# A change to a kernel

A Trainium2 kernel in Tile for eight cores. Each change is traced through the code before it is run; then its result is given, and at the end why.

## The inputs

From the reference program:

~~~python
kernel_name = 'mk_conv_attn_hybrid_d2_conv_nchw384_2a8d00'
~~~

The reference program's inputs, by name, type and shape, before any split over the cores:

~~~text
x: bfloat16 [8, 384, 32, 32]
L0_conv_qkv_w: bfloat16 [384, 1152]
L0_conv_qkv_b: bfloat16 [1152]
L0_conv_proj_w: bfloat16 [384, 384]
L0_conv_proj_b: bfloat16 [384]
L0_conv_mlp_w1: bfloat16 [2, 192]
L0_conv_mlp_b1: bfloat16 [192]
L0_conv_mlp_w2: bfloat16 [192, 8]
L0_conv_mlp_b2: bfloat16 [8]
L1_attn_qkv_w: bfloat16 [1152, 384]
L1_attn_proj_w: bfloat16 [384, 384]
L1_attn_proj_b: bfloat16 [384]
L1_ffn_W1: bfloat16 [1536, 384]
L1_ffn_b1: bfloat16 [1536]
L1_ffn_W2: bfloat16 [384, 1536]
L1_ffn_b2: bfloat16 [384]
~~~

## The kernel

This version passes the check below. Parts that the changes do not touch are left out, as marked.

~~~python
import math
from collections import deque
from contextlib import ExitStack
import numpy as np
import ml_dtypes
import concourse.bass as bass
import concourse.tile as tile
from concourse import mybir
from concourse.libnrt import PhysicalAddress
from concourse.replica_groups import get_dma_mask_from_physical, logical_to_physical_core_id
F32 = mybir.dt.float32
BF = mybir.dt.bfloat16
ALU = mybir.AluOpType
ACTF = mybir.ActivationFunctionType
AX = mybir.AxisListType
L = 128.0 - 1e-5
HOT = {(0, 1, 3), (1, 1, 2)}
BIG = 2.0**100
def input_shard_spec():
    return {"x": (("core_a", "core_b", "hbm"), None, None, None)}
def _consts():
    c = {}
    A = np.zeros((128, 3, 32), np.float32)
    AT = np.zeros((32, 3, 128), np.float32)
# ... lines 25 to 39 left out
    M = np.full((128, 2), BIG, np.float32)
# ... lines 41 to 49 left out
    for h in range(2):
        rows = slice(64 * h, 64 * h + 64)
        for t in range(4):
            i8[rows, t, 2 * t + h] = 1.0
# ... lines 54 to 57 left out
    g = np.zeros((2, 63, 64), np.float32)
    g[0] = np.arange(-31, 33)[None, :]
    g[1] = np.arange(-31, 32)[:, None]
    return c, b, g.reshape(2, 4032)
PE, ACT, DVE, POOL, SP = (
# ... lines 63 to 68 left out
OFF = dict(
    E=0, hid=32, xb=48, xg=54, xgr=150.25, grid=60, tabS=68, wqp=76.5, wq0=82.5, hold=32,
    w1n=132, wp1n=139, w1T=57.5, F1=48, F2=57, y1=66, t1b=66, tsq=72, xp=78,
    qT=90, kT=98, V0=106, O0=114, wp0n=122, OT0=126, t2=90, t2b=102, u=108, O1=114, tsq2=120,
    t1=132, V1=144, qk1=150.25, OT1=126, wp1T=162.25, AT=162.5, y2=132, res=144, rt2=150.25,
    GT1=0, f1n=6, f2n=15, GT2=24, ymx=26, ymn=27, gath=0,
)
def kernel(tc: tile.TileContext, ins: dict, outs: list) -> None:
    nc = tc.nc
    out = outs[0]
    V, S, P, T = nc.vector, nc.scalar, nc.gpsimd, nc.tensor
    es = ExitStack()
    AR = es.enter_context(tc.tile_pool(name="arena", bufs=1))
    K = es.enter_context(tc.tile_pool(name="keep", bufs=1))
    W = es.enter_context(tc.tile_pool(name="work", bufs=2))
    PT = es.enter_context(tc.tile_pool(name="pt", bufs=8))
    dram = es.enter_context(tc.tile_pool(name="dram", bufs=1, space=bass.MemoryType.DRAM))
    psS = es.enter_context(tc.tile_pool(name="psS", bufs=2, space=bass.MemoryType.PSUM))
    psA = es.enter_context(tc.tile_pool(name="psA", bufs=2, space=bass.MemoryType.PSUM))
    psM = es.enter_context(tc.tile_pool(name="psM", bufs=2, space=bass.MemoryType.PSUM))
    def big(nm, shape, dt):
        return AR.tile(shape, dt, name=nm, offset=int(OFF[nm] * 1024))
    def wf():
        return W.tile([128, 512], F32, name="wf", tag="wf", bufs=4)
    def wb():
        return W.tile([128, 512], BF, name="wb", tag="wb", bufs=8)
    def pm_():
        return psM.tile([128, 512], F32, name="pm")
    cf, cb, cg = _consts()
    def const(nm, arr, dt, eng):
        if dt == BF:
            arr = arr.astype(ml_dtypes.bfloat16)
        h = nc.inline_tensor(np.ascontiguousarray(arr))
        t = big(nm, list(arr.shape), dt) if nm in OFF else K.tile(list(arr.shape), dt, name="c_" + nm)
        eng.dma_start(out=t[:], in_=h[:, :])
        return t
    x = ins["x"].rearrange("o (t p) h w -> p (o t) (h w)", p=128)
    xb = big("xb", [128, 3, 1024], BF)
    for ct in range(3):
        nc.sync.dma_start(out=xb[:, ct, :], in_=x[:, ct, :])
    grid = const("grid", cg, BF, nc.scalar)
    w1m = K.tile([2, 192], BF, name="w1m")
    nc.scalar.dma_start(out=w1m[:], in_=ins["L0_conv_mlp_w1"][:, :])
    b1m = K.tile([128, 2], BF, name="b1m")
    b1v = ins["L0_conv_mlp_b1"].rearrange("(p o) -> p o", o=1)
    nc.scalar.dma_start(out=b1m[:, 0:1], in_=b1v[0:128, :])
    nc.scalar.dma_start(out=b1m[0:64, 1:2], in_=b1v[128:192, :])
    nc.scalar.dma_start(out=b1m[64:128, 1:2], in_=b1v[128:192, :])
    cA = const("A", cf["A"], F32, nc.scalar)
    cAT = const("AT", cf["AT"], F32, nc.scalar)
    wq0 = big("wq0", [128, 3, 1152], BF)
    for ct in range(3):
        nc.sync.dma_start(out=wq0[:, ct, :], in_=ins["L0_conv_qkv_w"].rearrange("(t p) o -> p t o", p=128)[:, ct, :])
    w2p = K.tile([128, 2, 32], BF, name="w2p")
    V.memset(w2p[:], 0.0)
    w2v = ins["L0_conv_mlp_w2"]
    nc.sync.dma_start(out=w2p[:, 0, 0:8], in_=w2v[0:128, :])
    nc.sync.dma_start(out=w2p[0:64, 1, 0:8], in_=w2v[128:192, :])
    nc.sync.dma_start(out=w2p[64:128, 1, 0:8], in_=w2v[128:192, :])
    b2m = K.tile([128, 1], BF, name="b2m")
    V.memset(b2m[:], 0.0)
    for g in range(4):
        nc.sync.dma_start(out=b2m[32 * g : 32 * g + 8, :], in_=ins["L0_conv_mlp_b2"].rearrange("(p o) -> p o", o=1))
    bq = K.tile([128, 8], BF, name="bq")
    V.memset(bq[:], 0.0)
    qkb = ins["L0_conv_qkv_b"]
    for h in range(2):
        nc.sync.dma_start(
            out=bq[64 * h : 64 * h + 48, :], in_=qkb[0:768].rearrange("(j h d) -> d h j", h=2, d=48)[:, h, :]
        )
    bv = K.tile([128, 3], BF, name="bv")
    nc.sync.dma_start(out=bv[:], in_=qkb[768:1152].rearrange("(t p) -> p t", p=128))
    cB = const("B", cb, BF, nc.sync)
    eye, cen = cB[:, 0:128], cB[:, 128:256]
    i8 = cB[:, 256:288].rearrange("p (t r) -> p t r", r=8)
    t8 = cB[:, 288:800].rearrange("p (t r) -> p t r", r=128)
    G1, G2 = cB[:, 800:860], cB[:, 860:875]
    wp0n = big("wp0n", [128, 3, 384], BF)
    nc.sync.dma_start(out=wp0n[:], in_=ins["L0_conv_proj_w"].rearrange("(t p) c -> p t c", p=128))
    bp0 = K.tile([128, 3], BF, name="bp0")
    nc.sync.dma_start(out=bp0[:], in_=ins["L0_conv_proj_b"].rearrange("(t p) -> p t", p=128))
    w1n = big("w1n", [128, 9, 384], BF)
    nc.sync.dma_start(out=w1n[:], in_=ins["L1_attn_qkv_w"].rearrange("(t p) c -> p t c", p=128))
    wp1n = big("wp1n", [128, 3, 384], BF)
    nc.sync.dma_start(out=wp1n[:], in_=ins["L1_attn_proj_w"].rearrange("(t p) c -> p t c", p=128))
    man = tc.manual_schedule(engines={PE, ACT, DVE, POOL})
    man.__enter__()
    st = K.tile([128, 3, 2, 6], F32, name="st")
    mv = K.tile([128, 3, 2], F32, name="mv")
    me = K.tile([128, 3, 2], F32, name="me")
    mhalf = K.tile([128, 4], F32, name="mhalf")
    P.memset(mhalf[:], -0.5)
    V1 = big("V1", [128, 8, 6, 65], BF)
    P.memset(V1[:, :, :, 64:65], 1.0)
    b1f = K.tile([128, 2], F32, name="b1f")
    P.tensor_copy(b1f[:], b1m[:])
    for ct in range(3):
        for hf in range(2):
            V.bn_stats(st[:, ct, hf, :], xb[:, ct, hf * 512 : hf * 512 + 512])
        V.bn_aggr(mv[:, ct, :], st[:, ct, :, :])
    V.tensor_copy(me[:, :, 0], mv[:, :, 0])
    V.tensor_tensor(me[:, :, 1], mv[:, :, 0], mv[:, :, 0], op=ALU.mult)
    V.tensor_tensor(me[:, :, 1], me[:, :, 1], mv[:, :, 1], op=ALU.add)
    hid = big("hid", [128, 6 * 1008], BF)
    def hidden(k):
        ps = psS.tile([128, 2, 512], F32, name="ps")
        for q in range(2):
            if k < 4:
                m0 = (2 * k + q) * 504
                T.matmul(ps[:, q, 0:504], w1m[:, 0:128], grid[:, m0 : m0 + 504], start=True, stop=True)
            else:
                for r in range(2):
                    m0 = r * 2016 + (2 * (k - 4) + q) * 504
                    T.matmul(
                        ps[64 * r : 64 * r + 64, q, 0:504], w1m[:, 128:192], grid[:, m0 : m0 + 504], start=True, stop=True
                    )
        S.activation(
            hid[:, k * 1008 : k * 1008 + 1008].rearrange("p (q n) -> p q n", q=2),
            ps[:, :, 0:504],
            ACTF.Gelu,
            bias=b1f[:, (0 if k < 4 else 1) : (1 if k < 4 else 2)],
            scale=1.0 / 31.0,
        )
    for k in range(3):
        hidden(k)
    pg = pm_()
    for ct in range(3):
        T.matmul(pg[0:32, 0:2], cA[:, ct * 32 : ct * 32 + 32], me[:, ct, :], start=ct == 0, stop=ct == 2)
    gs = K.tile([32, 2], F32, name="gs")
    gt = K.tile([32, 2], F32, name="gt")
    V.tensor_copy(gs[:], pg[0:32, 0:2])
    V.tensor_tensor(gt[:, 0:1], gs[:, 0:1], gs[:, 0:1], op=ALU.mult)
    V.tensor_tensor(gt[:, 0:1], gs[:, 1:2], gt[:, 0:1], op=ALU.subtract)
    V.tensor_scalar(gt[:, 0:1], gt[:, 0:1], 0.0, 1e-5, op0=ALU.max, op1=ALU.add)
    P.tensor_tensor(gt[:, 0:1], gt[:, 0:1], mhalf[0:32, 0:1], op=ALU.pow)
    V.scalar_tensor_tensor(gt[:, 1:2], gs[:, 0:1], -1.0, gt[:, 0:1], op0=ALU.mult, op1=ALU.mult)
    pg2 = pm_()
    for ct in range(3):
        T.matmul(pg2[:, 2 * ct : 2 * ct + 2], cAT[:, ct * 128 : ct * 128 + 128], gt[:], start=True, stop=True)
    sc = K.tile([128, 3, 2], F32, name="sc")
    V.tensor_copy(sc[:], pg2[:, 0:6].rearrange("p (t k) -> p t k", k=2))
    wqp = big("wqp", [128, 3, 8, 2, 64], BF)
    P.memset(wqp[:], 0.0)
    for ct in range(3):
        P.tensor_copy(wqp[:, ct, :, :, 0:48], wq0[:, ct, 0:768].rearrange("p (j h d) -> p j h d", h=2, d=48))
    bqf = K.tile([128, 8], F32, name="bqf")
    P.tensor_copy(bqf[:], bq[:])
    b2f = K.tile([128, 1], F32, name="b2f")
    P.tensor_copy(b2f[:], b2m[:])
    xg = big("xg", [128, 3, 1024], BF)
    xgr = big("xgr", [128, 3, 1024], BF)
    for ct in range(3):
        V.tensor_scalar(xg[:, ct, :], xb[:, ct, :], sc[:, ct, 0:1], sc[:, ct, 1:2], op0=ALU.mult, op1=ALU.add)
    for ct in range(3):
        V.tensor_scalar(
            xgr[:, ct, :].rearrange("p (y x) -> p y x", x=32),
            xb[:, ct, :].rearrange("p (y x) -> p y x", x=32)[:, :, ::-1],
            sc[:, ct, 0:1],
            sc[:, ct, 1:2],
            op0=ALU.mult,
            op1=ALU.add,
        )
    for k in range(3, 6):
        hidden(k)
    qT = big("qT", [128, 4, 1024], BF)
    kT = big("kT", [128, 4, 1024], BF)
    V0 = big("V0", [128, 8, 8, 49], BF)
    V.memset(V0[:, :, :, 48:49], 1.0)
    def l0_qk(j, hf, eng="v"):
        ps = pm_()
        for ct in range(3):
            T.matmul(
                ps[:],
                wqp[:, ct, j, :, :].rearrange("p h d -> p (h d)"),
                (xg if j < 4 else xgr)[:, ct, hf * 512 : hf * 512 + 512],
                start=ct == 0,
                stop=ct == 2,
            )
        if j < 4:
            dst = qT[:, j, :].rearrange("p (x y) -> p y x", y=32)[:, hf * 16 : hf * 16 + 16, :]
            V.tensor_scalar(dst, ps[:].rearrange("p (y x) -> p y x", x=32), bqf[:, j : j + 1], None, op0=ALU.add)
        else:
            V.tensor_scalar(kT[:, j - 4, hf * 512 : hf * 512 + 512], ps[:], bqf[:, j : j + 1], None, op0=ALU.add)
    def l0_v(kt):
        ps = pm_()
        for ct in range(3):
            T.matmul(
                ps[:, 0:384], xgr[:, ct, kt * 128 : kt * 128 + 128], wq0[:, ct, 768:1152], start=ct == 0, stop=ct == 2
            )
        V.tensor_copy(V0[:, kt, :, 0:48], ps[:, 0:384].rearrange("p (h d) -> p h d", d=48))
    l0_qk(0, 0)
    l0_qk(0, 1)
    l0_qk(4, 0)
    tabS = big("tabS", [128, 1008], BF)
    ps = psS.tile([128, 2, 512], F32, name="ps")
    for q in range(2):
        for g in range(4):
            m0 = (2 * g + q) * 504
            T.matmul(ps[32 * g : 32 * g + 32, q, 0:504], w2p[:, 0, :], hid[:, m0 : m0 + 504], start=True, stop=False)
        for g in range(4):
            r, c0 = g // 2, 4032 + ((2 * g + q) % 4) * 504
            rr = slice(64 * r, 64 * r + 64)
            T.matmul(ps[32 * g : 32 * g + 32, q, 0:504], w2p[rr, 1, :], hid[rr, c0 : c0 + 504], start=False, stop=True)
    S.preload_act_table_set("natural_log_exp_and_others")
    S.activation(tabS[:].rearrange("p (q n) -> p q n", q=2), ps[:, :, 0:504], ACTF.Exp, bias=b2f[:, 0:1])
    tab = dram.tile([8, 4032], BF, name="tab")
    for g in range(4):
        nc.sync.dma_start(out=tab[:, g * 1008 : g * 1008 + 1008], in_=tabS[32 * g : 32 * g + 8, :])
    E = big("E", [128, 8, 2048], BF)
    tap = tab[:]
    for h in range(8):
        for a in range(4):
            nc.sync.dma_start(
                out=E[32 * a : 32 * a + 32, h, 0:2044],
                in_=bass.AP(tap.tensor, tap.offset + h * 4032 + 3 - a, [[64, 32], [1, 2044]]),
            )
    E4 = E[:].rearrange("p h (x u) -> p h x u", u=64)
    cM = const("M", cf["M"], F32, nc.sync)
    vecs = K.tile([128, 24], BF, name="vecs")
    vecf = K.tile([128, 24], F32, name="vecf")
    nc.sync.dma_start(out=vecs[:, 0:3], in_=ins["L1_attn_proj_b"].rearrange("(t p) -> p t", p=128))
    nc.sync.dma_start(out=vecs[:, 3:15], in_=ins["L1_ffn_b1"].rearrange("(t p) -> p t", p=128))
    nc.sync.dma_start(out=vecs[:, 15:18], in_=ins["L1_ffn_b2"].rearrange("(t p) -> p t", p=128))
    bp1f, fb1f, fb2f = vecf[:, 0:3], vecf[:, 3:15], vecf[:, 15:18]
    ones = K.tile([128, 128], BF, name="ones")
    onesf = K.tile([1, 128], F32, name="onesf")
    eyef = K.tile([128, 128], F32, name="eyef")
    cb63 = K.tile([128, 1], F32, name="cb63")
    epst = K.tile([128, 1], F32, name="epst")
# ... lines 298 to 304 left out
    bp0f = K.tile([128, 3], F32, name="bp0f")
    def late_x():
        for ct in range(3):
            P.tensor_copy(
                xp[:, ct, :].rearrange("p (x y) -> p y x", y=32), xb[:, ct, :].rearrange("p (y x) -> p y x", x=32)
            )
        pb = pm_()
        for ct in range(3):
            for k in range(3):
                T.matmul(
                    pb[:, ct : ct + 1], wp0n[:, k, ct * 128 : ct * 128 + 128], bv[:, k : k + 1], start=k == 0, stop=k == 2
                )
        V.tensor_tensor(bp0f[:], pb[:, 0:3], bp0[:], op=ALU.add)
    w1T = big("w1T", [128, 3, 1152], BF)
    wp1T = big("wp1T", [128, 3, 384], BF)
    def l1_weights():
        rs = K.tile([128, 9], F32, name="w1rs")
        for j0 in range(0, 9, 3):
            def red(j0=j0):
                for j in range(j0, j0 + 3):
                    jk = wb()
                    S.activation(jk[:, 0:384], w1n[:, j, :], ACTF.Copy, scale=1.0 / 384, accum_out=rs[:, j : j + 1])
                for j in range(j0, j0 + 3):
                    P.tensor_scalar(w1n[:, j, :], w1n[:, j, :], rs[:, j : j + 1], 0.0, op0=ALU.subtract, op1=ALU.add)
            yield red
        for j0 in range(0, 9, 3):
            for ct in range(3):
                def tr(j0=j0, ct=ct):
                    ps = pm_()
                    for j in range(j0, j0 + 3):
                        T.matmul(
                            ps[:, (j - j0) * 128 : (j - j0) * 128 + 128],
                            w1n[:, j, ct * 128 : ct * 128 + 128],
                            cen if j < 6 else eye,
                            start=True,
                            stop=True,
                        )
                    V.tensor_copy(w1T[:, ct, j0 * 128 : j0 * 128 + 384], ps[:, 0:384])
                yield tr
        for ct in range(3):
            def trp(ct=ct):
                ps = pm_()
                for j in range(3):
                    T.matmul(
                        ps[:, j * 128 : j * 128 + 128], wp1n[:, j, ct * 128 : ct * 128 + 128], eye, start=True, stop=True
                    )
                V.tensor_copy(wp1T[:, ct, :], ps[:, 0:384])
# ... lines 352 to 361 left out
    class Block:
        def __init__(self, l, hf, p):
            self.l, self.hf, self.p = l, hf, p
            self.hs = slice(hf * 512, hf * 512 + 512)
            self.pt = {}
        def scores(self, kt, dst=None):
            k, q, o = (kT, qT, 0) if self.l == 0 else (qk1, qk1, 3)
            ps = psS.tile([128, 2, 512], F32, name="ps")
            for h in range(2):
                r = slice(64 * h, 64 * h + 64)
                T.matmul(
                    ps[:, h, :], k[r, o + self.p, kt * 128 : kt * 128 + 128], q[r, self.p, self.hs], start=True, stop=True
                )
            pt = PT.tile([128, 2, 512], BF, name="pt", tag="pt", bufs=8) if dst is None else dst
            S.activation(pt[:], ps[:], ACTF.Exp, scale=s0 if self.l == 0 else 0.125)
            self.pt[kt] = pt
        def emult(self, kt, eng):
            off = 28 - 4 * kt
            pt = self.pt[kt][:].rearrange("p h (x y) -> p h x y", y=32)
            eng.tensor_tensor(
                pt,
                pt,
                E4[:, 2 * self.p : 2 * self.p + 2, self.hf * 16 : self.hf * 16 + 16, off : off + 32],
                op=ALU.mult,
            )
        def pv(self, kt):
            pt = self.pt[kt]
            if kt == 0:
                n = 1 if self.l == 0 else 2
                self.acc = [psA.tile([128, 512], F32, name="acc") for r in range(n)]
            for h in range(2):
                for c in range(4):
                    if self.l == 0:
                        g = h * 4 + c
                        o, v = self.acc[0][:, g * 49 : g * 49 + 49], V0[:, kt, 2 * self.p + h, :]
                        first, last = g == 0, g == 7
                    else:
                        o, v = self.acc[h][:, c * 65 : c * 65 + 65], V1[:, kt, 2 * self.p + h, :]
                        first, last = c == 0, c == 3
                    T.matmul(
                        o, pt[:, h, c * 128 : c * 128 + 128], v, start=kt == 0 and first, stop=kt == 7 and last
                    )
        def finish(self):
            rc = W.tile([128, 8], F32, name="rc", bufs=3)
            if self.l == 0:
                a = self.acc[0][:, 0:392].rearrange("p (h c e) -> p h c e", h=2, e=49)
                V.reciprocal(rc[:], a[:, :, :, 48])
                V.tensor_tensor(
                    OT0[:, self.hf, :, self.p * 96 : self.p * 96 + 96].rearrange("p c (h d) -> p h c d", h=2),
                    a[:, :, :, 0:48],
                    rc[:].rearrange("p (h c) -> p h c", h=2).unsqueeze(3).to_broadcast([128, 2, 4, 48]),
                    op=ALU.mult,
                )
            else:
                for h in range(2):
                    a = self.acc[h][:, 0:260].rearrange("p (c e) -> p c e", e=65)
                    V.reciprocal(rc[:, 4 * h : 4 * h + 4], a[:, :, 64])
                    c0 = (2 * self.p + h) * 64
                    V.tensor_tensor(
                        OT1[:, self.hf, :, c0 : c0 + 64],
                        a[:, :, 0:64],
                        rc[:, 4 * h : 4 * h + 4].unsqueeze(2).to_broadcast([128, 4, 64]),
                        op=ALU.mult,
                    )
    def flip(l, hf, ct, eng="v"):
        OT, O = (OT0, O0) if l == 0 else (OT1, O1)
        ps = pm_()
        for c in range(4):
            T.matmul(
                ps[:, c * 128 : c * 128 + 128], OT[:, hf, c, ct * 128 : ct * 128 + 128], eye, start=True, stop=True
            )
        if eng == "v":
            V.tensor_copy(O[:, ct, hf * 512 : hf * 512 + 512], ps[:])
        else:
            S.activation(O[:, ct, hf * 512 : hf * 512 + 512], ps[:], ACTF.Copy)
    chain, back = deque(), []
    def drive(steps, pvs, post, rate):
        n, done, i = len(steps), 0, 0
        when = {}
        while i < n or done < len(pvs) or chain:
            if i < n:
                b, kt, dst = steps[i]
                b.scores(kt, dst)
                when[id(b), kt] = i
            for _ in range(2):
                if done < len(pvs):
                    b, kt, lag = pvs[done]
                    if (id(b), kt) in when and when[id(b), kt] + lag <= i:
                        b.pv(kt)
                        done += 1
                        if kt == 7:
                            b.finish()
                            key = (b.l, b.hf, b.p)
                            for f in post.get(key, []):
                                chain.append((i + (0 if key in HOT else 2), f))
            for _ in range(rate(i)):
                if chain and chain[0][0] <= i:
                    chain.popleft()[1]()
            live = [t for t in back if t[0] <= i]
            need = 0
            for j, t in enumerate(live):
                need = max(need, -(-(j + 1) // max(1, t[1] - i)))
            for t in live[:need]:
                t[2]()
                back.remove(t)
            if 1 <= i <= n and steps[i - 1][0].l == 0:
                b, kt, _ = steps[i - 1]
                b.emult(kt, P if i % 4 == 2 and i < 60 else V)
            i += 1
    def l0_proj(hf, ct):
        hs = slice(hf * 512, hf * 512 + 512)
        ps = pm_()
        for k in range(3):
            T.matmul(ps[:], wp0n[:, k, ct * 128 : ct * 128 + 128], O0[:, k, hs], start=k == 0, stop=k == 2)
        V.scalar_tensor_tensor(t1[:, ct, hs], ps[:], bp0f[:, ct : ct + 1], xp[:, ct, hs], op0=ALU.add, op1=ALU.add)
        if hf == 1:
            V.tensor_copy(t1b[:, ct, hs], t1[:, ct, hs])
        else:
            P.tensor_copy(t1b[:, ct, hs], t1[:, ct, hs])
        P.tensor_tensor(tsq[:, ct, hs], t1b[:, ct, hs], t1b[:, ct, hs], op=ALU.mult)
    def l1_qk(hf, js, fast):
        hs = slice(hf * 512, hf * 512 + 512)
        n = len(js)
        raws, sqs = [], []
        for j in js:
            def mm(j=j):
                ps = pm_()
                for ct in range(3):
                    T.matmul(ps[:], w1T[:, ct, j * 128 : j * 128 + 128], t1b[:, ct, hs], start=ct == 0, stop=ct == 2)
                raw, sq = wb(), wb()
                V.tensor_copy(raw[:], ps[:])
                if fast:
                    S.activation(sq[:], ps[:], ACTF.Square)
                else:
                    P.tensor_tensor(sq[:], raw[:], raw[:], op=ALU.mult)
                raws.append(raw)
                sqs.append(sq)
            yield mm
        r = W.tile([8, 512], BF, name="r8", bufs=2)
        def nrm():
            ps = pm_()
            for i in range(n):
                T.matmul(ps[0 : 2 * n, :], i8[:, i, 0 : 2 * n], sqs[i][:], start=i == 0, stop=i == n - 1)
            ln = W.tile([8, 512], F32, name="ln8", bufs=1)
            S.activation(ln[0 : 2 * n, :], ps[0 : 2 * n, :], ACTF.Ln)
            S.activation(r[0 : 2 * n, :], ln[0 : 2 * n, :], ACTF.Exp, bias=cb63[0 : 2 * n, 0:1], scale=-0.5)
        yield nrm
        for i, j in enumerate(js):
            def ap(i=i, j=j):
                bc = pm_()
                T.matmul(bc[:], t8[0 : 2 * n, i, :], r[0 : 2 * n, :], start=True, stop=True)
                V.tensor_tensor(qk1[:, j, hs], raws[i][:], bc[:], op=ALU.mult)
            yield ap
    def l1_v(hf):
        r1 = W.tile([128, 4], F32, name="r1", bufs=2)
        def stats():
            ps = pm_()
            for k in range(4):
                ks = slice((4 * hf + k) * 128, (4 * hf + k) * 128 + 128)
                for q, src in enumerate((t1b, tsq)):
                    for ct in range(3):
# ... lines 523 to 525 left out
            mm = W.tile([128, 4, 2], F32, name="mm")
            V.tensor_scalar(mm[:], ps[:, 0:8].rearrange("p (k q) -> p k q", q=2), 1.0 / 384, None, op0=ALU.mult)
            vr = W.tile([128, 4], F32, name="vr")
            V.tensor_tensor(vr[:], mm[:, :, 0], mm[:, :, 0], op=ALU.mult)
            V.tensor_tensor(vr[:], mm[:, :, 1], vr[:], op=ALU.subtract)
            V.tensor_scalar(vr[:], vr[:], 0.0, None, op0=ALU.max)
            S.activation(vr[:], vr[:], ACTF.Ln, bias=epst[:, 0:1])
            S.activation(r1[:], vr[:], ACTF.Exp, scale=-0.5)
        yield stats
        for k in range(4):
# ... lines 536 to 553 left out
            yield vk
    def mk(f, *a):
        return lambda: f(*a)
    t2 = big("t2", [128, 3, 1024], F32)
# ... lines 558 to 560 left out
    def l1_proj(hf, ct):
        hs = slice(hf * 512, hf * 512 + 512)
        ps = pm_()
        for p in range(3):
            T.matmul(ps[:], wp1T[:, p, ct * 128 : ct * 128 + 128], O1[:, p, hs], start=p == 0, stop=p == 2)
        V.scalar_tensor_tensor(t2[:, ct, hs], ps[:], bp1f[:, ct : ct + 1], t1[:, ct, hs], op0=ALU.add, op1=ALU.add)
        if hf == 0:
            P.tensor_copy(t2b[:, ct, hs], t2[:, ct, hs])
            P.tensor_tensor(tsq2[:, ct, hs], t2b[:, ct, hs], t2b[:, ct, hs], op=ALU.mult)
        else:
            S.activation(t2b[:, ct, hs], t2[:, ct, hs], ACTF.Copy)
            S.activation(tsq2[:, ct, hs], t2[:, ct, hs], ACTF.Square)
    def ln2(hf):
        hs = slice(hf * 512, hf * 512 + 512)
        mn, rr, vr = wf(), wf(), wf()
# ... lines 576 to 589 left out
        for ct in range(3):
            def b(ct=ct):
                df = wf()
                P.tensor_tensor(df[:], t2[:, ct, hs], mn[:], op=ALU.subtract)
                V.tensor_tensor(u[:, ct, hs], df[:], rr[:], op=ALU.mult)
# ... lines 595 to 597 left out
    def ffn_weights():
# ... lines 599 to 604 left out
        for (wn, nt, nf, fw, G, GT, mask, dst, cnt, nm) in (
            (f1n, 12, 384, 384, G1, cGT1, cM[:, 0:1], F1, 307 * 384, "1"),
            (f2n, 3, 1536, 512, G2, cGT2, cM[:, 1:2], F2, 76 * 1536, "2"),
        ):
            gm = K.tile([5, 1], F32, name="gm" + nm)
            mt = K.tile([128, nt], F32, name="mt" + nm)
# ... lines 611 to 629 left out
                def dif(k0=k0, step=step, wn=wn, mt=mt, nt=nt, mask=mask):
                    for k in range(k0, k0 + step):
                        P.tensor_scalar(
                            wn[:, k, :],
                            wn[:, k, :],
                            mask if k == nt - 1 else BIG,
                            mt[:, k : k + 1],
                            op0=ALU.mult,
                            op1=ALU.add,
                        )
                yield dif
            for k0 in range(0, nt, 4):
                kn = min(4, nt - k0)
                for c in range(nf // 128):
                    def tr(c=c, k0=k0, kn=kn, wn=wn, dst=dst):
                        ps = pm_()
                        for k in range(kn):
                            T.matmul(
                                ps[:, k * 128 : k * 128 + 128],
                                wn[:, k0 + k, c * 128 : c * 128 + 128],
                                eye,
                                start=True,
                                stop=True,
                            )
                        V.tensor_scalar(
                            dst[:, c, k0 * 128 : (k0 + kn) * 128],
                            ps[:, 0 : kn * 128],
                            1.0,
                            -1.0,
                            op0=ALU.min,
                            op1=ALU.max,
                        )
                    yield tr
    y1 = big("y1", [128, 12, 1024], BF)
    y1m = K.tile([128, 26], F32, name="y1m")
# ... lines 665 to 667 left out
    def ymset():
        P.memset(ymx[:], 0.0)
        P.memset(ymn[:], 0.0)
    def ffn1(hf, o):
        hs = slice(hf * 512, hf * 512 + 512)
        ps = pm_()
        for ct in range(3):
            T.matmul(ps[:], F1[:, ct, o * 128 : o * 128 + 128], u[:, ct, hs], start=ct == 0, stop=ct == 2)
        if hf == 0 or o % 4 == 3:
            V.tensor_scalar(
                y1[:, o, hs],
                ps[:],
                fb1f[:, o : o + 1],
                None,
                op0=ALU.add,
                op1=ALU.max,
                accum_out=y1m[:, 12 * hf + o : 12 * hf + o + 1],
            )
        else:
            S.activation(y1[:, o, hs], ps[:], ACTF.Identity, bias=fb1f[:, o : o + 1])
            V.tensor_tensor(ymx[:], ymx[:], y1[:, o, hs], op=ALU.max)
        V.tensor_tensor(ymn[:], ymn[:], y1[:, o, hs], op=ALU.min)
    back.append((0, 3, mk(l0_qk, 4, 1)))
    for kt in range(8):
        back.append((0, kt + 4, mk(l0_v, kt)))
    for p in range(1, 4):
        for j, hf in ((p, 0), (p + 4, 0), (p + 4, 1), (p, 1)):
            back.append((0, 8 * p + (4 if (j, hf) == (p + 4, 1) else 0), mk(l0_qk, j, hf)))
    back.append((0, 33, late_x))
    for f in l1_weights():
        back.append((6, 36, f))
    back.sort(key=lambda t: t[1])
    b0 = {(hf, p): Block(0, hf, p) for hf in range(2) for p in range(4)}
    b1 = {(hf, p): Block(1, hf, p) for hf in range(2) for p in range(3)}
    hold = big("hold", [128, 8, 2, 512], BF)
    steps = [(b0[hf, p], kt, None) for hf in range(2) for p in range(4) for kt in range(8)]
    for p in range(3):
        for kt in range(4):
            steps.append((b1[0, p], kt, None if p == 0 else hold[:, 4 * p - 4 + kt, :, :]))
    steps += [(b1[0, p], kt, None) for p in range(3) for kt in range(4, 8)]
    steps += [(b1[1, p], kt, None) for p in range(3) for kt in range(8)]
    pvs = [(b0[hf, p], kt, 2 if (hf, p) == (1, 3) and kt > 3 else 4) for hf in range(2) for p in range(4) for kt in range(8)]
    pvs += [(b1[hf, p], kt, 2) for hf in range(2) for p in range(3) for kt in range(8)]
    post = {
        (0, 0, 1): [mk(flip, 0, 0, 0)],
        (0, 0, 2): [mk(flip, 0, 0, 1)],
        (0, 0, 3): [mk(flip, 0, 0, 2)]
        + [mk(l0_proj, 0, ct) for ct in range(3)]
        + list(l1_qk(0, [0, 3], False))
        + list(l1_v(0))
        + list(l1_qk(0, [1, 4], False))
        + list(l1_qk(0, [2, 5], False)),
        (0, 1, 1): [mk(flip, 0, 1, 0)],
        (0, 1, 2): [mk(flip, 0, 1, 1)],
        (0, 1, 3): [mk(flip, 0, 1, 2)]
        + [mk(l0_proj, 1, ct) for ct in range(3)]
        + list(l1_qk(1, [3], True))
        + list(l1_qk(1, [4, 5], True))
        + list(l1_v(1)),
        (1, 0, 0): [mk(flip, 1, 0, 0)],
        (1, 0, 1): [mk(flip, 1, 0, 1)],
        (1, 0, 2): [mk(flip, 1, 0, 2)]
        + [mk(l1_proj, 0, ct) for ct in range(3)]
        + list(ln2(0))
        + [mk(ffn1, 0, o) for o in range(12)],
        (1, 1, 0): [mk(flip, 1, 1, 0)],
        (1, 1, 1): [mk(flip, 1, 1, 1)],
        (1, 1, 2): [mk(flip, 1, 1, 2, "s")]
        + [mk(l1_proj, 1, ct) for ct in range(3)]
        + list(ln2(1))
        + [mk(ffn1, 1, o) for o in range(12)],
    }
    for f in l1_qk(1, [0, 1, 2], False):
        back.append((74, 87, f))
    back.append((74, 80, ymset))
    for k, f in enumerate(ffn_weights()):
        back.append((74, 92 if k < 14 else 110, f))
    back.sort(key=lambda t: t[1])
    drive(steps, pvs, post, lambda i: 2 if 64 <= i < 80 else 1 if i < 112 else 40)
    def gamma(mx, n, nm):
        g1 = K.tile([128, 1], F32, name=nm + "1")
        V.tensor_reduce(g1[:], mx[:, 0:n], axis=AX.X, op=ALU.max)
        ps = pm_()
        T.transpose(ps[0:1, 0:128], g1[:], eyef[:])
        g2 = K.tile([1, 4], F32, name=nm + "2")
        V.tensor_reduce(g2[:, 0:1], ps[0:1, 0:128], axis=AX.X, op=ALU.max)
        V.tensor_scalar(g2[:, 1:2], g2[:, 0:1], 1e-5, 1.0 / 128.0, op0=ALU.add, op1=ALU.mult)
        V.reciprocal(g2[:, 0:1], g2[:, 1:2])
        V.tensor_scalar(g2[:, 2:3], g2[:, 1:2], -L, None, op0=ALU.mult)
        V.tensor_scalar(g2[:, 1:2], g2[:, 1:2], L, None, op0=ALU.mult)
        ps = pm_()
        T.matmul(ps[:, 0:3], onesf[:], g2[:, 0:3], start=True, stop=True)
        g = K.tile([128, 3], F32, name=nm)
        V.tensor_copy(g[:], ps[:, 0:3])
# ... lines 762 to 766 left out
    for ct in range(2):
        tt = psS.tile([128, 2, 512], F32, name="ps")
        for hf in range(2):
            y2p[ct, hf] = tt[:, hf, :]
    for hf in range(2):
        y2p[2, hf] = psA.tile([128, 512], F32, name="acc")[:]
# ... lines 773 to 775 left out
        for ct in range(3):
# ... lines 777 to 785 left out
    y2m = K.tile([128, 6], F32, name="y2m")
    for ct in range(3):
        for hf in range(2):
# ... lines 789 to 796 left out
    for ct in range(3):
# ... lines 798 to 843 left out
~~~

## The check

Each version is built for the chip and then run in the instruction-level simulator with its race detector on. The run must end, and the outputs must be finite and agree with the reference within bounds. A version can fail by a data race, a semaphore race, a deadlock, NaN or inf, wrong values, a read of memory that it has not written, or a refusal by the build. The simulator fills memory that was never written with NaN and refuses most reads of bytes that still belong to an earlier tile. Tile gives a tile its slot at its first write; tiles of one tag take their slots in the order in which the code first writes them, while other ready work may be reordered; a deadlock over slots is found when the kernel is built.

## Change 1, to the kernel above

~~~diff
--- before.py
+++ after.py
@@ -102,23 +102,25 @@
         t = big(nm, list(arr.shape), dt) if nm in OFF else K.tile(list(arr.shape), dt, name="c_" + nm)
         eng.dma_start(out=t[:], in_=h[:, :])
         return t
-    x = ins["x"].rearrange("o (t p) h w -> p (o t) (h w)", p=128)
-    xb = big("xb", [128, 3, 1024], BF)
-    for ct in range(3):
-        nc.sync.dma_start(out=xb[:, ct, :], in_=x[:, ct, :])
+    S.preload_act_table_set("gelu_and_others")
     grid = const("grid", cg, BF, nc.scalar)
     w1m = K.tile([2, 192], BF, name="w1m")
     nc.scalar.dma_start(out=w1m[:], in_=ins["L0_conv_mlp_w1"][:, :])
     b1m = K.tile([128, 2], BF, name="b1m")
     b1v = ins["L0_conv_mlp_b1"].rearrange("(p o) -> p o", o=1)
+    x = ins["x"].rearrange("o (t p) h w -> p (o t) (h w)", p=128)
+    xb = big("xb", [128, 3, 1024], BF)
+    nc.sync.dma_start(out=xb[:, 0, :], in_=x[:, 0, :])
     nc.scalar.dma_start(out=b1m[:, 0:1], in_=b1v[0:128, :])
+    nc.sync.dma_start(out=xb[:, 1, :], in_=x[:, 1, :])
     nc.scalar.dma_start(out=b1m[0:64, 1:2], in_=b1v[128:192, :])
     nc.scalar.dma_start(out=b1m[64:128, 1:2], in_=b1v[128:192, :])
-    cA = const("A", cf["A"], F32, nc.scalar)
-    cAT = const("AT", cf["AT"], F32, nc.scalar)
+    nc.sync.dma_start(out=xb[:, 2, :], in_=x[:, 2, :])
     wq0 = big("wq0", [128, 3, 1152], BF)
     for ct in range(3):
         nc.sync.dma_start(out=wq0[:, ct, :], in_=ins["L0_conv_qkv_w"].rearrange("(t p) o -> p t o", p=128)[:, ct, :])
+    cA = const("A", cf["A"], F32, nc.gpsimd)
+    cAT = const("AT", cf["AT"], F32, nc.gpsimd)
     w2p = K.tile([128, 2, 32], BF, name="w2p")
     V.memset(w2p[:], 0.0)
     w2v = ins["L0_conv_mlp_w2"]
@@ -136,41 +138,31 @@
         nc.sync.dma_start(
             out=bq[64 * h : 64 * h + 48, :], in_=qkb[0:768].rearrange("(j h d) -> d h j", h=2, d=48)[:, h, :]
         )
-    bv = K.tile([128, 3], BF, name="bv")
-    nc.sync.dma_start(out=bv[:], in_=qkb[768:1152].rearrange("(t p) -> p t", p=128))
     cB = const("B", cb, BF, nc.sync)
     eye, cen = cB[:, 0:128], cB[:, 128:256]
     i8 = cB[:, 256:288].rearrange("p (t r) -> p t r", r=8)
     t8 = cB[:, 288:800].rearrange("p (t r) -> p t r", r=128)
     G1, G2 = cB[:, 800:860], cB[:, 860:875]
+    bv = K.tile([128, 3], BF, name="bv")
+    w1n = big("w1n", [128, 9, 384], BF)
+    nc.sync.dma_start(out=w1n[:], in_=ins["L1_attn_qkv_w"].rearrange("(t p) c -> p t c", p=128))
     wp0n = big("wp0n", [128, 3, 384], BF)
     nc.sync.dma_start(out=wp0n[:], in_=ins["L0_conv_proj_w"].rearrange("(t p) c -> p t c", p=128))
+    nc.sync.dma_start(out=bv[:], in_=qkb[768:1152].rearrange("(t p) -> p t", p=128))
     bp0 = K.tile([128, 3], BF, name="bp0")
     nc.sync.dma_start(out=bp0[:], in_=ins["L0_conv_proj_b"].rearrange("(t p) -> p t", p=128))
-    w1n = big("w1n", [128, 9, 384], BF)
-    nc.sync.dma_start(out=w1n[:], in_=ins["L1_attn_qkv_w"].rearrange("(t p) c -> p t c", p=128))
     wp1n = big("wp1n", [128, 3, 384], BF)
     nc.sync.dma_start(out=wp1n[:], in_=ins["L1_attn_proj_w"].rearrange("(t p) c -> p t c", p=128))
     man = tc.manual_schedule(engines={PE, ACT, DVE, POOL})
     man.__enter__()
-    st = K.tile([128, 3, 2, 6], F32, name="st")
-    mv = K.tile([128, 3, 2], F32, name="mv")
-    me = K.tile([128, 3, 2], F32, name="me")
     mhalf = K.tile([128, 4], F32, name="mhalf")
     P.memset(mhalf[:], -0.5)
+    wqp = big("wqp", [128, 3, 8, 2, 64], BF)
+    P.memset(wqp[:], 0.0)
     V1 = big("V1", [128, 8, 6, 65], BF)
     P.memset(V1[:, :, :, 64:65], 1.0)
-    b1f = K.tile([128, 2], F32, name="b1f")
-    P.tensor_copy(b1f[:], b1m[:])
-    for ct in range(3):
-        for hf in range(2):
-            V.bn_stats(st[:, ct, hf, :], xb[:, ct, hf * 512 : hf * 512 + 512])
-        V.bn_aggr(mv[:, ct, :], st[:, ct, :, :])
-    V.tensor_copy(me[:, :, 0], mv[:, :, 0])
-    V.tensor_tensor(me[:, :, 1], mv[:, :, 0], mv[:, :, 0], op=ALU.mult)
-    V.tensor_tensor(me[:, :, 1], me[:, :, 1], mv[:, :, 1], op=ALU.add)
     hid = big("hid", [128, 6 * 1008], BF)
-    def hidden(k):
+    for k in range(6):
         ps = psS.tile([128, 2, 512], F32, name="ps")
         for q in range(2):
             if k < 4:
@@ -186,35 +178,36 @@
             hid[:, k * 1008 : k * 1008 + 1008].rearrange("p (q n) -> p q n", q=2),
             ps[:, :, 0:504],
             ACTF.Gelu,
-            bias=b1f[:, (0 if k < 4 else 1) : (1 if k < 4 else 2)],
+            bias=b1m[:, (0 if k < 4 else 1) : (1 if k < 4 else 2)],
             scale=1.0 / 31.0,
         )
-    for k in range(3):
-        hidden(k)
+    st = K.tile([128, 3, 2, 6], F32, name="st")
+    mv = K.tile([128, 3, 2], F32, name="mv")
+    ms = K.tile([128, 3], F32, name="ms")
+    for ct in range(3):
+        for hf in range(2):
+            V.bn_stats(st[:, ct, hf, :], xb[:, ct, hf * 512 : hf * 512 + 512])
+        V.bn_aggr(mv[:, ct, :], st[:, ct, :, :])
+    V.tensor_tensor(ms[:], mv[:, :, 0], mv[:, :, 0], op=ALU.mult)
     pg = pm_()
     for ct in range(3):
-        T.matmul(pg[0:32, 0:2], cA[:, ct * 32 : ct * 32 + 32], me[:, ct, :], start=ct == 0, stop=ct == 2)
-    gs = K.tile([32, 2], F32, name="gs")
-    gt = K.tile([32, 2], F32, name="gt")
-    V.tensor_copy(gs[:], pg[0:32, 0:2])
-    V.tensor_tensor(gt[:, 0:1], gs[:, 0:1], gs[:, 0:1], op=ALU.mult)
-    V.tensor_tensor(gt[:, 0:1], gs[:, 1:2], gt[:, 0:1], op=ALU.subtract)
-    V.tensor_scalar(gt[:, 0:1], gt[:, 0:1], 0.0, 1e-5, op0=ALU.max, op1=ALU.add)
-    P.tensor_tensor(gt[:, 0:1], gt[:, 0:1], mhalf[0:32, 0:1], op=ALU.pow)
-    V.scalar_tensor_tensor(gt[:, 1:2], gs[:, 0:1], -1.0, gt[:, 0:1], op0=ALU.mult, op1=ALU.mult)
+        T.matmul(pg[0:32, 0:2], cA[:, ct * 32 : ct * 32 + 32], mv[:, ct, :], start=ct == 0, stop=False)
+    for ct in range(3):
+        T.matmul(pg[0:32, 1:2], cA[:, ct * 32 : ct * 32 + 32], ms[:, ct : ct + 1], start=False, stop=ct == 2)
+    gt = K.tile([32, 3], F32, name="gt")
+    V.tensor_copy(gt[:, 1:2], pg[0:32, 0:1])
+    V.scalar_tensor_tensor(gt[:, 2:3], gt[:, 1:2], gt[:, 1:2], pg[0:32, 1:2], op0=ALU.mult, op1=ALU.subtract)
+    V.tensor_scalar(gt[:, 2:3], gt[:, 2:3], -1.0, 0.0, op0=ALU.mult, op1=ALU.max)
+    V.tensor_scalar(gt[:, 2:3], gt[:, 2:3], 1e-5, None, op0=ALU.add)
+    P.tensor_tensor(gt[:, 0:1], gt[:, 2:3], mhalf[0:32, 0:1], op=ALU.pow)
+    V.scalar_tensor_tensor(gt[:, 1:2], gt[:, 1:2], -1.0, gt[:, 0:1], op0=ALU.mult, op1=ALU.mult)
+    for ct in range(3):
+        V.tensor_copy(wqp[:, ct, :, :, 0:48], wq0[:, ct, 0:768].rearrange("p (j h d) -> p j h d", h=2, d=48))
     pg2 = pm_()
     for ct in range(3):
-        T.matmul(pg2[:, 2 * ct : 2 * ct + 2], cAT[:, ct * 128 : ct * 128 + 128], gt[:], start=True, stop=True)
+        T.matmul(pg2[:, 2 * ct : 2 * ct + 2], cAT[:, ct * 128 : ct * 128 + 128], gt[:, 0:2], start=True, stop=True)
     sc = K.tile([128, 3, 2], F32, name="sc")
     V.tensor_copy(sc[:], pg2[:, 0:6].rearrange("p (t k) -> p t k", k=2))
-    wqp = big("wqp", [128, 3, 8, 2, 64], BF)
-    P.memset(wqp[:], 0.0)
-    for ct in range(3):
-        P.tensor_copy(wqp[:, ct, :, :, 0:48], wq0[:, ct, 0:768].rearrange("p (j h d) -> p j h d", h=2, d=48))
-    bqf = K.tile([128, 8], F32, name="bqf")
-    P.tensor_copy(bqf[:], bq[:])
-    b2f = K.tile([128, 1], F32, name="b2f")
-    P.tensor_copy(b2f[:], b2m[:])
     xg = big("xg", [128, 3, 1024], BF)
     xgr = big("xgr", [128, 3, 1024], BF)
     for ct in range(3):
@@ -228,8 +221,30 @@
             op0=ALU.mult,
             op1=ALU.add,
         )
-    for k in range(3, 6):
-        hidden(k)
+    tabS = big("tabS", [128, 1008], BF)
+    ps = psS.tile([128, 2, 512], F32, name="ps")
+    for q in range(2):
+        for g in range(4):
+            m0 = (2 * g + q) * 504
+            T.matmul(ps[32 * g : 32 * g + 32, q, 0:504], w2p[:, 0, :], hid[:, m0 : m0 + 504], start=True, stop=False)
+        for g in range(4):
+            r, c0 = g // 2, 4032 + ((2 * g + q) % 4) * 504
+            rr = slice(64 * r, 64 * r + 64)
+            T.matmul(ps[32 * g : 32 * g + 32, q, 0:504], w2p[rr, 1, :], hid[rr, c0 : c0 + 504], start=False, stop=True)
+    S.preload_act_table_set("natural_log_exp_and_others")
+    S.activation(tabS[:].rearrange("p (q n) -> p q n", q=2), ps[:, :, 0:504], ACTF.Exp, bias=b2m[:, 0:1])
+    tab = dram.tile([8, 4032], BF, name="tab")
+    for g in range(4):
+        nc.sync.dma_start(out=tab[:, g * 1008 : g * 1008 + 1008], in_=tabS[32 * g : 32 * g + 8, :])
+    E = big("E", [128, 8, 2048], BF)
+    tap = tab[:]
+    for h in range(8):
+        for a in range(4):
+            nc.sync.dma_start(
+                out=E[32 * a : 32 * a + 32, h, 0:2044],
+                in_=bass.AP(tap.tensor, tap.offset + h * 4032 + 3 - a, [[64, 32], [1, 2044]]),
+            )
+    E4 = E[:].rearrange("p h (x u) -> p h x u", u=64)
     qT = big("qT", [128, 4, 1024], BF)
     kT = big("kT", [128, 4, 1024], BF)
     V0 = big("V0", [128, 8, 8, 49], BF)
@@ -246,9 +261,9 @@
             )
         if j < 4:
             dst = qT[:, j, :].rearrange("p (x y) -> p y x", y=32)[:, hf * 16 : hf * 16 + 16, :]
-            V.tensor_scalar(dst, ps[:].rearrange("p (y x) -> p y x", x=32), bqf[:, j : j + 1], None, op0=ALU.add)
+            V.tensor_scalar(dst, ps[:].rearrange("p (y x) -> p y x", x=32), bq[:, j : j + 1], None, op0=ALU.add)
         else:
-            V.tensor_scalar(kT[:, j - 4, hf * 512 : hf * 512 + 512], ps[:], bqf[:, j : j + 1], None, op0=ALU.add)
+            V.tensor_scalar(kT[:, j - 4, hf * 512 : hf * 512 + 512], ps[:], bq[:, j : j + 1], None, op0=ALU.add)
     def l0_v(kt):
         ps = pm_()
         for ct in range(3):
@@ -259,30 +274,6 @@
     l0_qk(0, 0)
     l0_qk(0, 1)
     l0_qk(4, 0)
-    tabS = big("tabS", [128, 1008], BF)
-    ps = psS.tile([128, 2, 512], F32, name="ps")
-    for q in range(2):
-        for g in range(4):
-            m0 = (2 * g + q) * 504
-            T.matmul(ps[32 * g : 32 * g + 32, q, 0:504], w2p[:, 0, :], hid[:, m0 : m0 + 504], start=True, stop=False)
-        for g in range(4):
-            r, c0 = g // 2, 4032 + ((2 * g + q) % 4) * 504
-            rr = slice(64 * r, 64 * r + 64)
-            T.matmul(ps[32 * g : 32 * g + 32, q, 0:504], w2p[rr, 1, :], hid[rr, c0 : c0 + 504], start=False, stop=True)
-    S.preload_act_table_set("natural_log_exp_and_others")
-    S.activation(tabS[:].rearrange("p (q n) -> p q n", q=2), ps[:, :, 0:504], ACTF.Exp, bias=b2f[:, 0:1])
-    tab = dram.tile([8, 4032], BF, name="tab")
-    for g in range(4):
-        nc.sync.dma_start(out=tab[:, g * 1008 : g * 1008 + 1008], in_=tabS[32 * g : 32 * g + 8, :])
-    E = big("E", [128, 8, 2048], BF)
-    tap = tab[:]
-    for h in range(8):
-        for a in range(4):
-            nc.sync.dma_start(
-                out=E[32 * a : 32 * a + 32, h, 0:2044],
-                in_=bass.AP(tap.tensor, tap.offset + h * 4032 + 3 - a, [[64, 32], [1, 2044]]),
-            )
-    E4 = E[:].rearrange("p h (x u) -> p h x u", u=64)
     cM = const("M", cf["M"], F32, nc.sync)
     vecs = K.tile([128, 24], BF, name="vecs")
     vecf = K.tile([128, 24], F32, name="vecf")
@@ -323,9 +314,9 @@
             def red(j0=j0):
                 for j in range(j0, j0 + 3):
                     jk = wb()
-                    S.activation(jk[:, 0:384], w1n[:, j, :], ACTF.Copy, scale=1.0 / 384, accum_out=rs[:, j : j + 1])
+                    S.activation(jk[:, 0:384], w1n[:, j, :], ACTF.Copy, scale=-1.0 / 384, accum_out=rs[:, j : j + 1])
                 for j in range(j0, j0 + 3):
-                    P.tensor_scalar(w1n[:, j, :], w1n[:, j, :], rs[:, j : j + 1], 0.0, op0=ALU.subtract, op1=ALU.add)
+                    P.tensor_scalar(w1n[:, j, :], w1n[:, j, :], 1.0, rs[:, j : j + 1], op0=ALU.mult, op1=ALU.add)
             yield red
         for j0 in range(0, 9, 3):
             for ct in range(3):
@@ -436,13 +427,14 @@
             S.activation(O[:, ct, hf * 512 : hf * 512 + 512], ps[:], ACTF.Copy)
     chain, back = deque(), []
     def drive(steps, pvs, post, rate):
-        n, done, i = len(steps), 0, 0
+        n, done, i, mul = len(steps), 0, 0, 0
         when = {}
         while i < n or done < len(pvs) or chain:
             if i < n:
                 b, kt, dst = steps[i]
                 b.scores(kt, dst)
-                when[id(b), kt] = i
+                if b.l == 1:
+                    when[id(b), kt] = i
             for _ in range(2):
                 if done < len(pvs):
                     b, kt, lag = pvs[done]
@@ -464,9 +456,12 @@
             for t in live[:need]:
                 t[2]()
                 back.remove(t)
-            if 1 <= i <= n and steps[i - 1][0].l == 0:
-                b, kt, _ = steps[i - 1]
-                b.emult(kt, P if i % 4 == 2 and i < 60 else V)
+            for _ in range(2):
+                if mul < i and mul < n and steps[mul][0].l == 0 and i >= 5:
+                    b, kt, _ = steps[mul]
+                    b.emult(kt, P if mul % 4 == 1 and 12 < mul < 58 else V)
+                    when[id(b), kt] = i
+                    mul += 1
             i += 1
     def l0_proj(hf, ct):
         hs = slice(hf * 512, hf * 512 + 512)
@@ -493,7 +488,7 @@
                 if fast:
                     S.activation(sq[:], ps[:], ACTF.Square)
                 else:
-                    P.tensor_tensor(sq[:], raw[:], raw[:], op=ALU.mult)
+                    V.tensor_tensor(sq[:], raw[:], raw[:], op=ALU.mult)
                 raws.append(raw)
                 sqs.append(sq)
             yield mm
@@ -689,7 +684,7 @@
         V.tensor_tensor(ymn[:], ymn[:], y1[:, o, hs], op=ALU.min)
     back.append((0, 3, mk(l0_qk, 4, 1)))
     for kt in range(8):
-        back.append((0, kt + 4, mk(l0_v, kt)))
+        back.append((0, kt // 2 + 6, mk(l0_v, kt)))
     for p in range(1, 4):
         for j, hf in ((p, 0), (p + 4, 0), (p + 4, 1), (p, 1)):
             back.append((0, 8 * p + (4 if (j, hf) == (p + 4, 1) else 0), mk(l0_qk, j, hf)))
@@ -706,7 +701,7 @@
             steps.append((b1[0, p], kt, None if p == 0 else hold[:, 4 * p - 4 + kt, :, :]))
     steps += [(b1[0, p], kt, None) for p in range(3) for kt in range(4, 8)]
     steps += [(b1[1, p], kt, None) for p in range(3) for kt in range(8)]
-    pvs = [(b0[hf, p], kt, 2 if (hf, p) == (1, 3) and kt > 3 else 4) for hf in range(2) for p in range(4) for kt in range(8)]
+    pvs = [(b0[hf, p], kt, 1 if (hf, p) == (1, 3) and kt > 3 else 3 if (hf, p) != (0, 0) else 1) for hf in range(2) for p in range(4) for kt in range(8)]
     pvs += [(b1[hf, p], kt, 2) for hf in range(2) for p in range(3) for kt in range(8)]
     post = {
         (0, 0, 1): [mk(flip, 0, 0, 0)],
~~~

### Trace

1. Inventory, in the diff's order.
- Loads: a `gelu_and_others` preload is added; `xb` loads interleave with the `b1m` loads; `cA` and `cAT` move to the gpsimd queue.
- `w1n` now loads before `wp0n`, and `bv` after `wp0n`.
- Front: the `wqp` memset moves up; `b1f`, `me` are gone; six hidden steps run in one loop with `bias=b1m`.
- Group statistics: `mv` and new `ms` feed bank `pg`; `gt` becomes [32, 3]; the `wqp` copies go to V; `bqf`, `b2f` are gone.
- The table, `tab` and `E` block moves ahead of `l0_qk`; `bq` and `b2m` are used as bf16 scalars.
- `red` flips the sign of `rs`.
- `drive`: a counter `mul`; `when` for layer 0 is set at `emult`.
- `sq` moves to V; `l0_v` deadlines and `pvs` lags change.

2. Loads. `xb` at 48..54 KiB and `grid` at 60..67.875 are disjoint. `cAT` has 1536 B at 162.5 and `wp1T` starts at 162.25; `wp1T` is written only in `trp`, after the `pg2` matmuls. Both moved constants are F32 to F32, so the gpsimd DMA is a plain copy. `bv` has its tile() earlier, but its only printed write, the DMA, still precedes `late_x`.

3. Early `wqp`: 3*8*2*64*2 = 6144 B, 76.5..82.5, against `wq0` from 82.5, `tabS` 68..69.97 and `grid` ending at 67.875. No early tile shares it. `tsq` (72..78) and `xp` (78) do overlap, but they are first written in `l0_proj` and `late_x`. The memset on P precedes the V copies of columns 0:48 in program order, and Tile orders that write pair.

4. Hidden loop. `ps` from `psS` holds 2 banks with 2 slots, so matmul k waits on Gelu k-2. ACT waits on `b1m` and on PE alone. Is `b1m` complete? Column 0 has all 128 partitions; column 1 comes from 0:64 and 64:128. PSUM totals 4+2+2 = 8 banks, unchanged.

5. Are bf16 pointer scalars legal? For V, the Trainium skill (DVE scalar operands) says a [P, 1] pointer is read at its own dtype and converted, with bf16 probed exactly. Thus `bq[:, j : j + 1]` is covered; there is one pointer per instruction. For ACT, the skill's activation-table page allows bias as a per-partition SBUF pointer and says bf16 or fp32 work, without saying plainly that this names the bias. The 2-byte offset of `b1m[:, 1:2]` is element-aligned. `b2m` is memset whole and then partly loaded, so no lane is unwritten. A residual risk of build refusal remains on the ACT bias.

6. Statistics. ct=0 starts `pg[0:32, 0:2]`: bits clear, both columns written. ct=1,2 add mean and variance. Then three `start=False` matmuls add mean² to column 1, whose bits are set. Column 1 is the group's E[x²], as before with `me`. The `stop` flag comes only with column 1; PSUM page semantics give the last flag no effect on hardware, and Tile's dependency orders the read after the matmuls.

7. The chain: `gt1` = m; `gt2` = m*m - E; times -1, max 0; plus 1e-5; P's pow gives `gt0` = rstd from SBUF operands only; `gt1` = -m*rstd. In the `scalar_tensor_tensor`, `in0` and the scalar are SBUF and only `in1` is PSUM, all starting at partition 0, so one PSUM tensor input and one quadrant. `gt[:, 0:2]` is the same pair that `cAT` multiplied before. `gt2` is not read by it.

8. Moved table block. `hid` is 12096 B at 32..43.8 and all six slices are written before the `w2p` matmuls. `E` fills 0..32, where nothing earlier lives. For their data the sync DMAs wait on `tabS` and `tab` only, neither needing `l0_qk`. The Exp is preceded by the natural-log preload and no Gelu of the hidden loop follows it.

9. `red`: `accum_out` with scale -1/384 gives -mean, then w*1.0 + rs equals w - mean. An immediate followed by a pointer is the form `dif` already uses on P.

10. `drive`, first trips. i=0..4: no emult. i=5: mul 0,1, `when`=5. i=6: 2,3. i=7: 4,5. i=8: 6,7. i=9: mul 8 alone, since 9<9 fails. From then on mul = i-1 each step.
PV with lag 1: 0,1 at i=6; 2,3 at 7; 4,5 at 8; 6,7 at 9. For k≥8, `when` = k+1, lag 3, giving i = k+4.

11. Does PV read before emult in the program? No: `when` is set after `emult` and every lag is at least 1. Does `PT` overflow its 8 slots? At the scores of i=6, tiles 0..6 are live: 7. At i=7, 2..7: 6. At steady i, i-4..i: 5. So each slot wait points to PV work already emitted, and no cycle forms.

12. Is `V0` ready? PV comes before `back` in an iteration. The need formula forces everything with deadline d to be out by iteration d-1. Deadlines 6,6,7,7,8,8,9,9 put kt 0,1 out by i=5, 2,3 by 6, 4,5 by 7, 6,7 by 8: one iteration before each PV. `l0_qk(4, 1)` has deadline 3, out by 2, and the scores need it at 4.

13. Tail. PV 59 at i=63 and 60 with it; 61,62 at 64; `emult(63)` at i=64; PV 63 at 65. `mul`=64 meets a layer 1 step and stops. Previously 63 also ran at 65, so `finish` of (0,1,3) is unmoved. Block (0,0,3): k=31 at 35 as before, so `qk1` production keeps its distance from scores at i=64. Layer 1 sets `when` at scores, as before.

14. Do shifted `back` pops break arena overlaps? `w1T` (57.5..64.25) covers `xg` and `grid`. The list stays sorted by deadline: `l0_qk` items end at 28 and `late_x` at 33, before `l1_weights` at 36. Prefix removal keeps the `xg` and `wqp` reads ahead of `w1T` and `late_x`, and the deadlines, 28 at the latest, put the `xgr` reads ahead of `qk1`, which `chain` writes after PV 31 at i=35.

15. P emult for mul 13,17,..,57: each tile is touched once, by P or V. With `sq` on V the `wb` allocation order is unchanged: `raw`, then `sq`.

16. The omitted parts (`_consts`, `l1_v`, `ln2` and others) are not judged. The riskiest new access is PV on `V0` and `pt` at i=6..9; `kt // 2 + 6` and `when[id(b), kt] = i` close it. The remaining doubt is the bf16 ACT bias. The forecast is that the version will pass.

Verdict before the run: it passes the check (chance of passing: 83 in 100).

### Result

The version passed the check.

## Why change 1 passed

A near version read memory that it had not written, or went out of bounds:

~~~text
concourse.bass_interp.WorkerFailure: Worker process crashed during simulation: 1 (exit code 1), 2 (exit code 1), 3 (exit code 1), 4 (exit code 1), 5 (exit code 1), 6 (exit code 1), 7 (exit code 1), 8 (exit code 1)
Worker 1 raised RuntimeError: Attempt to read data for sbuf tensor V0_310 (id: 37) accessed memory that's partially uninitialized
(The other workers' errors are in this exception's `raised`, and on stderr.)
~~~

From that version to this one:

~~~diff
--- before.py
+++ after.py
@@ -685,5 +685,5 @@
     back.append((0, 3, mk(l0_qk, 4, 1)))
     for kt in range(8):
-        back.append((0, kt + 4, mk(l0_v, kt)))
+        back.append((0, kt // 2 + 6, mk(l0_v, kt)))
     for p in range(1, 4):
         for j, hf in ((p, 0), (p + 4, 0), (p + 4, 1), (p, 1)):
~~~

The tightest place is the lead of `l0_v` over the first PV steps. `emult` now starts at i=5 with two per iteration and the first block's lag is 1, so PV reads `V0` for kt 0,1 at i=6, 2,3 at 7, 4,5 at 8 and 6,7 at 9. In `drive`, PV stands before the `back` work of the same iteration.

With `kt // 2 + 6` the need formula emits `l0_v` 0 at i=0, 1 and 2 at i=1, 3 and 4 at i=2, 5 at i=3, 6 at i=7 and 7 at i=8. Every key tile is written in the program before its PV; the last leads by one iteration.

With `kt + 4`, `l0_v` 0 to 4 go out at i=0 to 4. The three `l0_qk` items of deadline 8 take i=5 to 7, and `l0_v` 5 comes at i=8, after PV 5. PV 5 then reads `V0[:, 5, ...]`, of which only column 48 was set by `V.memset(V0[:, :, :, 48:49], 1.0)`. That fits the message's "partially uninitialized" on `V0_310`. The rule is in the code and the message: every byte of a tile that PV reads must be written earlier in program order than it is read.

The trace in hindsight. The forecast was right. Step 12 decided it: deadline d means out by d-1, and PV precedes `back`, so its bounds of i=5 to 8 against reads at i=6 to 9 are sound; the recounted emissions lie within them.

Step 10 is too wide in "For k≥8, `when` = k+1, lag 3, giving i = k+4": that holds for 8 to 59. PV 60 runs at 63, 61 and 62 at 64, 63 at 65, as step 13 itself gives.

The pass settles that build and simulator accept the bf16 `bias` of step 5; it shows nothing about a chip.

To carry over. When a change to a hand-ordered schedule moves a consumer earlier, run the deadline formula for each producer of its operands and compare emission iterations, counting which comes first within one iteration.
